# Last-layer edge convolution stage: double-buffered transposed operands, new ordering between the tensor, scalar and vector engines around the convolution banks, and fewer activation-table preloads

A Trainium2 kernel in raw Bass, reviewed for correctness before it was run.

## The reference

~~~python
import numpy as np
import jax
import jax.numpy as jnp
def _softmax(x, axis=-1):
    return jax.nn.softmax(x, axis=axis)
def _gelu(x):
    return jax.nn.gelu(x, approximate=True)
def _silu(x):
    return jax.nn.silu(x)
def _sigmoid(x):
    return jax.nn.sigmoid(x)
def _layernorm(x, axis=-1, eps=1e-05):
    m = jnp.mean(x, axis=axis, keepdims=True)
    v = jnp.var(x, axis=axis, keepdims=True)
    return (x - m) / jnp.sqrt(v + eps)
def _scatter_add(tgt, idx, src, axis=0):
    return tgt.at[idx].add(src)
def _segment_sum(src, seg, n):
    return jax.ops.segment_sum(src, seg, n)
kernel_name = 'mk_gnn_preln_d2_gnn_r64_2fb2da'
def setup_inputs(seed: int=0):
    np.random.seed(seed)
    _w = jnp.asarray
    def _rec_inputs():
        import jax
        import jax.numpy as jnp
        _gk = jax.random.key(seed)
        x = -0.0005121 + 1.001 * jax.random.normal(jax.random.fold_in(_gk, 1), (50000, 64), jnp.float32)
        src = jax.random.randint(jax.random.fold_in(_gk, 2), (25000,), 0, 50000, jnp.int32)
        dst = jnp.minimum((50000 * jax.random.uniform(jax.random.fold_in(_gk, 3), (25000,)) ** 2.0).astype(jnp.int32), 49999)
        _o = jnp.argsort(dst, stable=True)
        src = src[_o]
        dst = dst[_o]
        edge_attr_64 = -9.77346e-05 + 0.999888 * jax.random.normal(jax.random.fold_in(_gk, 12), (25000, 64), jnp.float32)
        return (x, src, dst, edge_attr_64)
    x, src, dst, edge_attr_64 = _rec_inputs()
    def _L0_gnn_setup():
        import jax, jax.numpy as jnp
        import numpy as np
        N_NODES = 50000
        N_EDGES = 9375
        D = 64
        H = 4
        L = 4
        NEG_SLOPE = 0.2
        def _gat_layer(h, src_e, dst_e, W, al, ar, b):
            fs = (h @ W).reshape(N_NODES, H, D)
            el = jnp.einsum('nhd,hd->nh', fs, al)
            er = jnp.einsum('nhd,hd->nh', fs, ar)
            e = jax.nn.leaky_relu(el[src_e] + er[dst_e], NEG_SLOPE)
            m = jax.ops.segment_max(e, dst_e, num_segments=N_NODES)
            m = jax.lax.stop_gradient(m)
            ex = jnp.exp(e - m[dst_e])
            denom = jax.ops.segment_sum(ex, dst_e, num_segments=N_NODES)
            alpha = ex / denom[dst_e]
            msg = alpha[:, :, None] * fs[src_e]
            rst = jax.ops.segment_sum(msg, dst_e, num_segments=N_NODES)
            rst = rst + b.reshape(1, H, D)
            return rst.sum(axis=1)
        key = jax.random.key(seed)
        ks = jax.random.split(key, 9)
        feat = jax.random.normal(ks[0], (N_NODES, D), dtype=jnp.float32)
        src = jax.random.randint(ks[1], (N_EDGES,), 0, N_NODES, dtype=jnp.int32)
        dst = jax.random.randint(ks[2], (N_EDGES,), 0, N_NODES, dtype=jnp.int32)
        Ws = jax.random.normal(ks[3], (L, D, H * D), dtype=jnp.float32) / np.sqrt(D)
        attn_l = jax.random.normal(ks[4], (L, H, D), dtype=jnp.float32) / np.sqrt(D)
        attn_r = jax.random.normal(ks[5], (L, H, D), dtype=jnp.float32) / np.sqrt(D)
        gat_bias = jax.random.normal(ks[6], (L, H * D), dtype=jnp.float32) * 0.02
        h_bias = jax.random.normal(ks[7], (D,), dtype=jnp.float32) * 0.02
        return {'feat': feat, 'src': src, 'dst': dst, 'Ws': Ws, 'attn_l': attn_l, 'attn_r': attn_r, 'gat_bias': gat_bias, 'h_bias': h_bias}
    _L0_gnn_all = _L0_gnn_setup()
    _L0_gnn_in = {k: v for k, v in _L0_gnn_all.items() if k in ('Ws', 'attn_l', 'attn_r', 'gat_bias', 'h_bias')}
    del _L0_gnn_all
    def _L1_gnn_setup():
        import jax, jax.numpy as jnp
        import numpy as np
        N_NODES = 50000
        N_EDGES = 12500
        ATOM_F = 64
        NBR_F = 64
        EPS = 1e-05
        def batch_norm(x, gamma, beta):
            mu = x.mean(axis=0)
            var = x.var(axis=0)
            return gamma * (x - mu) * jax.lax.rsqrt(var + EPS) + beta
        key = jax.random.key(seed)
        ks = jax.random.split(key, 8)
        d_in = 2 * ATOM_F + NBR_F
        d_out = 2 * ATOM_F
        return {'atom_in_fea': jax.random.normal(ks[0], (N_NODES, ATOM_F), dtype=jnp.float32), 'nbr_fea': jax.random.normal(ks[1], (N_EDGES, NBR_F), dtype=jnp.float32), 'edge_src': jax.random.randint(ks[2], (N_EDGES,), 0, N_NODES), 'edge_dst': jax.random.randint(ks[3], (N_EDGES,), 0, N_NODES), 'W_full': jax.random.normal(ks[4], (d_in, d_out), dtype=jnp.float32) / np.sqrt(d_in), 'b_full': jnp.zeros((d_out,), dtype=jnp.float32), 'bn1_g': jnp.ones((d_out,), dtype=jnp.float32), 'bn1_b': jnp.zeros((d_out,), dtype=jnp.float32), 'bn2_g': jnp.ones((ATOM_F,), dtype=jnp.float32), 'bn2_b': jnp.zeros((ATOM_F,), dtype=jnp.float32)}
    _L1_gnn_all = _L1_gnn_setup()
    _L1_gnn_in = {k: v for k, v in _L1_gnn_all.items() if k in ('W_full', 'b_full', 'bn1_g', 'bn1_b', 'bn2_g', 'bn2_b')}
    del _L1_gnn_all
    return {'x': x, 'src': src, 'dst': dst, 'edge_attr_64': edge_attr_64, 'L0_gnn_Ws': _L0_gnn_in['Ws'], 'L0_gnn_attn_l': _L0_gnn_in['attn_l'], 'L0_gnn_attn_r': _L0_gnn_in['attn_r'], 'L0_gnn_gat_bias': _L0_gnn_in['gat_bias'], 'L0_gnn_h_bias': _L0_gnn_in['h_bias'], 'L1_gnn_W_full': _L1_gnn_in['W_full'], 'L1_gnn_b_full': _L1_gnn_in['b_full'], 'L1_gnn_bn1_g': _L1_gnn_in['bn1_g'], 'L1_gnn_bn1_b': _L1_gnn_in['bn1_b'], 'L1_gnn_bn2_g': _L1_gnn_in['bn2_g'], 'L1_gnn_bn2_b': _L1_gnn_in['bn2_b']}
def reference(x, src, dst, edge_attr_64, L0_gnn_Ws, L0_gnn_attn_l, L0_gnn_attn_r, L0_gnn_gat_bias, L0_gnn_h_bias, L1_gnn_W_full, L1_gnn_b_full, L1_gnn_bn1_g, L1_gnn_bn1_b, L1_gnn_bn2_g, L1_gnn_bn2_b):
    import jax
    import jax.numpy as jnp
    def _L0_gnn_ref(feat, src, dst, Ws, attn_l, attn_r, gat_bias, h_bias):
        import jax, jax.numpy as jnp
        import numpy as np
        N_NODES = 50000
        N_EDGES = 9375
        D = 64
        H = 4
        L = 4
        NEG_SLOPE = 0.2
        def _gat_layer(h, src_e, dst_e, W, al, ar, b):
            fs = (h @ W).reshape(N_NODES, H, D)
            el = jnp.einsum('nhd,hd->nh', fs, al)
            er = jnp.einsum('nhd,hd->nh', fs, ar)
            e = jax.nn.leaky_relu(el[src_e] + er[dst_e], NEG_SLOPE)
            m = jax.ops.segment_max(e, dst_e, num_segments=N_NODES)
            m = jax.lax.stop_gradient(m)
            ex = jnp.exp(e - m[dst_e])
            denom = jax.ops.segment_sum(ex, dst_e, num_segments=N_NODES)
            alpha = ex / denom[dst_e]
            msg = alpha[:, :, None] * fs[src_e]
            rst = jax.ops.segment_sum(msg, dst_e, num_segments=N_NODES)
            rst = rst + b.reshape(1, H, D)
            return rst.sum(axis=1)
        loops = jnp.arange(N_NODES, dtype=src.dtype)
        src_e = jnp.concatenate([src, loops])
        dst_e = jnp.concatenate([dst, loops])
        h = feat
        for i in range(L):
            h = _gat_layer(h, src_e, dst_e, Ws[i], attn_l[i], attn_r[i], gat_bias[i])
        return h + h_bias
    def _L1_gnn_ref(atom_in_fea, nbr_fea, edge_src, edge_dst, W_full, b_full, bn1_g, bn1_b, bn2_g, bn2_b):
        import jax, jax.numpy as jnp
        import numpy as np
        N_NODES = 50000
        N_EDGES = 12500
        ATOM_F = 64
        NBR_F = 64
        EPS = 1e-05
        def batch_norm(x, gamma, beta):
            mu = x.mean(axis=0)
            var = x.var(axis=0)
            return gamma * (x - mu) * jax.lax.rsqrt(var + EPS) + beta
        atom_src = atom_in_fea[edge_src]
        atom_dst = atom_in_fea[edge_dst]
        total = jnp.concatenate([atom_src, atom_dst, nbr_fea], axis=1)
        total = batch_norm(total @ W_full + b_full, bn1_g, bn1_b)
        filter_fea, core_fea = jnp.split(total, 2, axis=1)
        nbr_msg = jax.nn.sigmoid(filter_fea) * jax.nn.softplus(core_fea)
        atom_update = jax.ops.segment_sum(nbr_msg, edge_dst, num_segments=atom_in_fea.shape[0])
        return jax.nn.softplus(atom_in_fea + batch_norm(atom_update, bn2_g, bn2_b))
    h = jnp.maximum(_layernorm(x, axis=-1), 0.0)
    x = x + _L0_gnn_ref(h, src, dst, L0_gnn_Ws, L0_gnn_attn_l, L0_gnn_attn_r, L0_gnn_gat_bias, L0_gnn_h_bias)
    h = jnp.maximum(_layernorm(x, axis=-1), 0.0)
    x = x + _L1_gnn_ref(h, edge_attr_64, src, dst, L1_gnn_W_full, L1_gnn_b_full, L1_gnn_bn1_g, L1_gnn_bn1_b, L1_gnn_bn2_g, L1_gnn_bn2_b)
    return x
_drawn_inputs = setup_inputs
def setup_inputs(seed=0):
    import zlib
    import numpy as np
    out = dict(_drawn_inputs(seed))
    spreads = {'L1_gnn_b_full': (0.0, 2.0),
     'L1_gnn_bn1_g': (1.0, 0.6),
     'L1_gnn_bn1_b': (0.0, 2.0),
     'L1_gnn_bn2_g': (1.0, 0.6),
     'L1_gnn_bn2_b': (0.0, 0.8)}
    factors = {'L0_gnn_h_bias': 28.526}
    for name, (base, spread) in spreads.items():
        noise = np.random.default_rng([zlib.crc32(name.encode()), seed]).standard_normal(out[name].shape)
        drawn = base * np.exp(spread * noise) if base else spread * noise
        out[name] = jnp.asarray(drawn.astype(out[name].dtype))
    for name, factor in factors.items():
        out[name] = (out[name] * factor).astype(out[name].dtype)
    return out
~~~

## The kernel before

This version passed the check below.

Parts that the change does not touch are left out, as marked.

~~~python
from contextlib import ExitStack
import concourse.bass as bass
from concourse import mybir
ALU = mybir.AluOpType
ACT = mybir.ActivationFunctionType
F32 = mybir.dt.float32
I32 = mybir.dt.int32
U8 = mybir.dt.uint8
BF16 = mybir.dt.bfloat16
AX_X = mybir.AxisListType.X
P = 128
D = 64
H = 4
L = 4
ROW = D + H
EDGE_W = D + 2 * H
CHAIN_W = (L - 1) * ROW
FIRST_W = CHAIN_W + 2 * H
HALF = 98
TILES = 2 * HALF
TPG = 4
GE = TPG * P
G = TILES // TPG
EP = TILES * P
CT = 7
CH = TILES // CT
CE = CT * P
Q = CH * H
NODE_T = 8
GN = NODE_T * P
NODE_T2 = 4
GN2 = NODE_T2 * P
EPS = 1e-5
SLOPE = 0.2
BIG = 1e30
FAR = 1 << 20
AHEAD = 4
ACT_TABLES = "natural_log_exp_and_others"
def at(k, back=0):
    return k + (AHEAD + 1 - back)
def pipelined(eng, stages, down=False, lead=4, slots=2):
    for i in range(G + lead):
        for lag, fn in stages:
# ... lines 44 to 54 left out
def build(nc, x, src, dst, edge_attr, Ws, attn_l, attn_r, gat_bias, h_bias, W_full, b_full,
          bn1_g, bn1_b, bn2_g, bn2_b, out):
    N = x.shape[0]
    E = src.shape[0]
    LAST_P = (N - (G - 1) * GN) // NODE_T
    LAST_E = E - (G - 1) * GE
# ... lines 61 to 64 left out
    PAD_DST = N + 1
    dram = lambda name, shape, dt=F32: nc.dram_tensor(name, shape, dt).ap()
# ... lines 67 to 74 left out
    def mem(stack, name, shape, dt=F32):
        return stack.enter_context(nc.sbuf_tensor(name, shape, dt))
    signals = []
    def sem(stack, name):
        signals.append(nc.alloc_semaphore(name=name))
        return signals[-1]
    def pool_dma_sem(name):
        return nc.alloc_semaphore(name=name)
# ... lines 83 to 89 left out
    def release_retired():
        for signal in retired:
            nc.release_semaphore(signal)
        retired.clear()
    with top:
# ... lines 95 to 131 left out
        banks = top.enter_context(nc.psum_tensor("banks", [P, 8, 512], F32))
# ... lines 133 to 135 left out
        X_SLOTS = 4
# ... lines 137 to 146 left out
        with ExitStack() as st:
# ... lines 148 to 181 left out
            WEIGHT_LOADS = 2 * (L + H + 1) + 2 + 3 + 3 + 2
            ROWS_CONVERTED, KEEP_READY, INDICES_READY, WEIGHTS_SUMMED = 1, 2, 8, 46
# ... lines 184 to 203 left out
            def _(sp):
# ... lines 205 to 225 left out
                for n, a in enumerate((attn_l, attn_r)):
                    flat = a.rearrange("l h f -> (l h f)")
                    sp.dma_start(a_raw[:, n].rearrange("p l n -> p (l n)"), lanes(flat, P)).then_inc(weights_loaded, 16)
                sp.dma_start(w_conv[:], W_full[0:P]).then_inc(weights_loaded, 16)
                for n, r in enumerate((0, D)):
                    sp.dma_start(w_conv3[r:r + D, n], W_full[P:P + D]).then_inc(weights_loaded, 16)
                for n, a in enumerate((b_full, bn1_g, bn1_b)):
                    sp.dma_start(bn_cols[:, n:n + 1], one_col(a)).then_inc(weights_loaded, 16)
# ... lines 234 to 327 left out
            def _(t):
# ... lines 329 to 336 left out
                for l in range(L):
                    t.wait_ge(dve_step, base + 8 * l)
                    t.matmul(bank[3][0:D, 0:D], w_sum[0:D, l], ident[0:D, 0:D], start=True, stop=True)
                    t.matmul(bank[3][0:D, D:2 * D], w_sum[0:D, l], chain_t[:, l], start=True, stop=True)
                    t.matmul(bank[3][0:D, 2 * D:2 * D + 1], w_sum[0:D, l], const_h[:, l:l + 1], start=True, stop=True).then_inc(pe_step, 1)
                    t.wait_ge(dve_step, base + 8 * l + 4)
                    if l < L - 1:
                        t.matmul(bank[4][0:D, 0:H], wsum_t[:, l], w_row[0:D, l, D:ROW], start=True, stop=True)
                    t.matmul(bank[4][0:D, 128:128 + ROW], chain_t[:, l + 1], w_row[0:D, l], start=True, stop=True)
                    t.matmul(bank[4][0:1, 256:256 + ROW], const_h[:, l + 1:l + 2], w_row[0:D, l], start=True, stop=True)
                    of = w_edge[:, l + 1, D + H:] if l < L - 1 else ident[0:D, 0:D]
                    t.matmul(bank[4][:, 384:384 + of.shape[-1]], c_rep[:], of, start=True, stop=True).then_inc(pe_step, 1)
        with ExitStack() as st:
            SLOTS = 4
            uses = [(G - s + SLOTS - 1) // SLOTS for s in range(SLOTS)]
            norm = mem(st, "norm", [P, 2, TPG, 2, D])
            square = mem(st, "square", [P, TPG * 2, D])
            norm_t = mem(st, "norm_t", [P, GE])
            chain_rows = mem(st, "chain_rows", [P, L - 1, TPG, ROW])
            stat = mem(st, "stat", [P, 2, 4, TPG, 2])
# ... lines 357 to 369 left out
            chain_saved = sem(st, "chain_saved")
            summed, mean, centered, squared, summed2, logged, rstd, normed, subtracted, norm_in_psum, norm_t_ready, \
                wide_ready, edges_in_psum, rows_ready, logits_ready = [
                    sem(st, f"e_{name}") for name in (
                        "summed", "mean", "centered", "squared", "summed2", "logged", "rstd", "normed", "subtracted",
                        "norm_in_psum", "norm_t_ready", "wide_ready", "edges_in_psum", "rows_ready", "logits_ready")]
            reached_ready = sem(st, "reached_ready")
            searched = sem(st, "searched")
# ... lines 378 to 383 left out
            COMPARES = 4
            pair_of = lambda k: 6 if k % 2 else 2
            LOADS_FROM, TABLES_AT, LOW_OUT_AT, LOW_IN_AT, LOW_READY = 2, CH + 4, CH + 5, CH + 6, 4
# ... lines 387 to 499 left out
            def _(s_):
                s_.preload_act_table_set(ACT_TABLES)
                for signal in (squared, logged, rstd, norm_t_ready, wide_ready, rows_ready, logits_ready):
                    s_.sem_inc(signal, AHEAD)
                def squares(k, g, s, turn):
# ... lines 505 to 512 left out
                def take(k, g, s, turn):
                    s_.wait_ge(norm_in_psum, at(k))
                    s_.wait_ge(edges_in_psum, at(k, back=1))
                    s_.activation(norm_t[:], bank[0][:], ACT.Copy).then_inc(norm_t_ready, 1)
                    s_.activation(wide[D:P, bass.ds(k * GE + 1, GE)], bank[0][D:P, :], ACT.Copy).then_inc(wide_ready, 1)
                def edge_out(k, g, s, turn):
                    tiles = bass.ds(k * TPG, TPG)
# ... lines 520 to 522 left out
                    for n in range(2):
                        last = s_.activation(chain_rows[:, :, 2 * n:2 * n + 2].rearrange("p l t w -> p t l w"),
                                             made[:, n, :, 0:CHAIN_W].rearrange("p t (l w) -> p t l w", w=ROW), ACT.Copy)
                    last.then_inc(rows_ready, 1)
                    s_.activation(edge[:, tiles, D:ROW].rearrange("p (b t) h -> p b t h", b=2), made[:, :, :, CHAIN_W:CHAIN_W + H], ACT.Copy)
                    s_.activation(self_logit[:, tiles].rearrange("p (b t) h -> p b t h", b=2), made[:, :, :, CHAIN_W + H:], ACT.Copy).then_inc(logits_ready, 1)
                pipelined(s_, ((1, squares), (1, scales), (2, edge_out), (1, take)), slots=SLOTS)
            @block.tensor
            def _(t_):
# ... lines 532 to 539 left out
                def edges(k, g, s, turn):
                    t_.wait_ge(norm_t_ready, at(k))
                    t_.wait_ge(logits_ready, at(k, back=1))
                    for t in range(TPG):
                        last = t_.matmul(bank[4 + t // 2][:, (t % 2) * FIRST_W:(t % 2 + 1) * FIRST_W], norm_t[:, t * P:(t + 1) * P], w_first[:],
                                         start=True, stop=True)
                    last.then_inc(edges_in_psum, 1)
                def search(k, g, s, turn):
# ... lines 548 to 556 left out
                def gate_ends(k, g, s, turn):
                    if k == LOW_OUT_AT:
                        t_.wait_ge(gate_own, LOW_READY)
                        for n in range(2):
                            t_.matmul(bank[1][0:1, n * Q:(n + 1) * Q], open_f[:, n, (CE - 1, 0)[n]:(CE, 1)[n]], by_head, start=True, stop=True).then_inc(low_t, 1)
                pipelined(t_, ((1, transposes), (0, search), (1, edges), (1, gate_ends)), slots=SLOTS)
        got_mem.close()
        def softmax_weights(l, alpha):
            with ExitStack() as st:
# ... lines 566 to 653 left out
                def _(s_):
                    s_.preload_act_table_set(ACT_TABLES)
                    for n in range(2):
                        for m in range(2):
                            cols = GE if m == 0 else CE - GE
                            s_.wait_ge(logit_t, 2 * n + m + 1)
                            s_.activation(logit[:, n, m * GE:m * GE + cols], bank[2 * n + m][0:Q, 0:cols], ACT.Copy).then_inc(logit_ready, 1)
                    for n in range(2):
                        s_.wait_ge(shifted, n + 1)
# ... lines 663 to 668 left out
                def _(t):
# ... lines 670 to 677 left out
                    for n in range(2):
                        t.wait_ge(scanned, 2 * n + 1)
                        t.matmul(bank[0][0:1, 0:Q], fwd[:, CE - 1:CE], by_head, start=True, stop=True).then_inc(ends_t, 1)
                        t.wait_ge(scanned, 2 * n + 2)
                        t.matmul(bank[1][0:1, 0:Q], rev[:, 0:1], by_head, start=True, stop=True).then_inc(ends_t, 1)
                        t.wait_ge(chained, n + 1)
                        t.matmul(bank[2][0:Q, 0:1], chain[:, n, 0, 0:Q], ones[0:1, 0:1], start=True, stop=True).then_inc(carry_t, 1)
                        t.matmul(bank[2][0:Q, 1:2], chain[:, n, 1, 2 * H:2 * H + Q], ones[0:1, 0:1], start=True, stop=True).then_inc(carry_t, 1)
                    t.wait_ge(alpha_q, 1)
                    for b in range(CT):
# ... lines 688 to 691 left out
        def messages(l, alpha):
            width = ROW if l < L - 1 else D
            first_row = EP if l < L - 1 else N
            with ExitStack() as st:
# ... lines 696 to 791 left out
                def _(s_):
                    s_.preload_act_table_set(ACT_TABLES)
                    for signal in (scaled_t_ready, ring_ready):
                        s_.sem_inc(signal, AHEAD)
                    def take(k, g, s, turn):
                        s_.wait_ge(scaled_in_psum, at(k))
                        s_.wait_ge(message_ready, at(k, back=2))
                        s_.activation(scaled_t[:, s, 0], bank[6 * s][:], ACT.Copy)
                        s_.activation(scaled_t[:, s, 1], bank[6 * s + 1][:], ACT.Copy).then_inc(scaled_t_ready, 1)
                    def to_ring(k, g, s, turn):
                        s_.wait_ge(summed, at(k))
                        s_.wait_ge(rows_in_psum, at(k, back=2))
                        s_.sem_inc(act_paced, 1)
                        s_.activation(ring[:, s], wide[:, bass.ds(g * GE + 1, GE)], ACT.Copy).then_inc(ring_ready, 1)
                    pipelined(s_, ((1, take), (2, to_ring)))
                @block.tensor
                def _(t_):
# ... lines 809 to 824 left out
                    def next_rows(k, g, s, turn):
                        t_.wait_ge(ring_ready, at(k))
                        t_.wait_ge(rows_ready, at(k, back=2))
                        for t in range(TPG):
                            last = t_.matmul(bank[4 + s][:, t * width:(t + 1) * width], ring[:, s, t * P:(t + 1) * P], w_row[:, l, 0:width],
                                             start=True, stop=True)
                        last.then_inc(rows_in_psum, 1)
                    pipelined(t_, ((1, transpose), (2, message), (3, next_rows)))
        def spread(l):
            with ExitStack() as st:
                SLOTS = 4
# ... lines 836 to 879 left out
                def _(sp):
# ... lines 881 to 898 left out
                    for s in range(2):
                        sp.sem_inc(x1_saved[s], 16)
                    pipelined(sp, ((0, load), (4, some(save_nodes)), (0, some(load_nodes))), down=True, slots=SLOTS)
                    for s in range(2):
                        sp.wait_ge(x1_saved[s], 32 * ((groups - s + 1) // 2) + 16)
                @block.tensor
                def _(t_):
                    for signal in (through, dst_in_psum):
                        t_.sem_inc(signal, AHEAD)
                    def weights(k, g, s, turn):
                        t_.wait_ge(spread_out, at(k, back=2))
                        t_.matmul(bank[s % 2][0:D], w_row[:, l, 0:D], wide[:, bass.ds(g * GE + 1, GE)], start=True, stop=True).then_inc(through, 1)
                    def dst_side(k, g, s, turn):
                        t_.wait_ge(wide_ready, at(k))
                        t_.wait_ge(self_ready, at(k, back=2))
                        for t in range(TPG):
                            here = wide[:, g * GE + 1 + t * P:g * GE + 1 + (t + 1) * P]
                            last = t_.matmul(bank[2 + s % 2][:, t * EDGE_W:(t + 1) * EDGE_W], here, w_edge_full[:, l + 1],
                                             start=True, stop=True)
                        last.then_inc(dst_in_psum, 1)
                    def n_transposes(k, g, s, turn):
# ... lines 920 to 924 left out
                    def n_outs(k, g, s, turn):
                        t_.wait_ge(n_t_ready, at(k))
                        t_.wait_ge(x1_ready, at(k, back=1))
                        for j in range(NODE_T2):
                            last = t_.matmul(bank[5][:, j * D:(j + 1) * D], n_norm_t[:, j * P:(j + 1) * P], w_node[:], start=True, stop=True)
                        last.then_inc(n_out, 1)
                    for signal in (n_in_psum, n_out):
                        t_.sem_inc(signal, AHEAD)
                    pipelined(t_, ((4, some(n_outs)), (0, weights), (3, some(n_transposes)), (2, dst_side)), down=True, slots=SLOTS)
                @block.vector
                def _(v):
# ... lines 936 to 983 left out
                    pipelined(v, ((3, some(n_normalize)), (1, end), (4, some(n_finish)), (1, back), (3, combine), (2, some(n_variance)),
                                  (1, some(n_sum)), (1, some(n_center))), down=True, slots=SLOTS)
                @block.scalar
                def _(s_):
                    s_.preload_act_table_set(ACT_TABLES)
                    s_.sem_inc(wide_ready, AHEAD)
                    def finish(k, g, s, turn):
                        s_.wait_ge(spread_out, at(k))
                        s_.sem_inc(act_paced, 1)
                        s_.activation(wide[D:P, bass.ds(g * GE + 1, GE)], h_new[:, s % 2], ACT.Copy).then_inc(wide_ready, 1)
                    def n_squares(k, g, s, turn):
                        s_.wait_ge(n_centered, at(k))
# ... lines 996 to 1002 left out
                    def n_take(k, g, s, turn):
                        s_.wait_ge(n_in_psum, at(k))
                        s_.wait_ge(n_out, at(k, back=1))
                        s_.activation(n_norm_t[:], bank[4][0:D + 1, :], ACT.Copy).then_inc(n_t_ready, 1)
                    for signal in (n_squared, n_logged, n_rstd, n_t_ready):
                        s_.sem_inc(signal, AHEAD)
                    pipelined(s_, ((1, finish), (3, some(n_take)), (2, some(n_scales)), (1, some(n_squares))), down=True, slots=SLOTS)
        def attention_step(l):
            with ExitStack() as st:
# ... lines 1012 to 1019 left out
                retire_signals()
        retire_signals()
        first_mem.close()
        for l in range(L):
            attention_step(l)
        layer_mem.close()
        bn_scale = mem(top, "bn_scale", [P, 2])
        with ExitStack() as st:
            l = L - 1
            keep = mem(st, "keep_last", [D, 2, GE], U8)
            h_new = mem(st, "h_new_last", [D, 2, GE])
            h_full = mem(st, "h_full_last", [D, 2, GE])
            x_again = mem(st, "x_last", [P, 2, TPG, D])
            norm = mem(st, "norm_last", [P, 2, TPG, 2, D])
            square = mem(st, "square_last", [P, TPG * 2 * D])
            norm_t = mem(st, "norm_t_last", [P, GE])
            attr = mem(st, "attr", [P, 2, TPG, D])
            attr_t = mem(st, "attr_t", [P, 2 * P])
            center_of = mem(st, "center_of", [D, D])
            stat = mem(st, "stat_last", [P, 2, 4, 2 * TPG])
            logs = mem(st, "logs_last", [P, 2 * TPG])
            conv_stat = mem(st, "conv_stat", [P, G, 6])
            moments = mem(st, "moments", [P, 4])
            keep_in = [sem(st, f"keep_last_in{s}") for s in range(2)]
            x_in = [sem(st, f"x_last_in{s}") for s in range(2)]
            attr_in = [sem(st, f"attr_in{s}") for s in range(2)]
            gathered = [pool_dma_sem(f"x1_gathered{s}") for s in range(2)]
            through, ended_ready, spread_out, full_ready, full_t, centered, squared, summed2, rstd_ready, \
                norm_ready, norm_in_psum, attr_in_psum, norm_t_ready, conv_ready, conv_kept, conv_counted, mid_taken = [
                    sem(st, f"{name}_last") for name in (
                        "through", "ended_ready", "spread_out", "full_ready", "full_t", "centered", "squared",
                        "summed2", "rstd_ready", "norm_ready", "norm_in_psum", "attr_in_psum", "norm_t_ready",
                        "conv_ready", "conv_kept", "conv_counted", "mid_taken")]
            center_set = sem(st, "center_set")
            own = sem(st, "own_last")
# ... lines 1055 to 1060 left out
            LEAD = 8
# ... lines 1062 to 1076 left out
            def _(sp):
# ... lines 1078 to 1085 left out
                def load_attr(k, g, s, turn):
# ... lines 1087 to 1096 left out
                    sp.dma_start(attr[:, s], edge_attr[bass.ds(g * GE, GE)].rearrange("(t p) f -> p t f", p=P)).then_inc(attr_in[s], 16)
                pipelined(sp, ((0, load), (2, load_x), (4, load_attr)), down=True, lead=LEAD)
            @block.tensor
            def _(t_):
                for signal in (through, full_t, norm_in_psum, attr_in_psum, conv_ready):
                    t_.sem_inc(signal, AHEAD)
                t_.wait_ge(center_set, 1)
                def weights(k, g, s, turn):
                    t_.wait_ge(spread_out, at(k, back=2))
                    t_.matmul(bank[s][0:D], w_row[:, l, 0:D], wide[:, bass.ds(g * GE + 1, GE)], start=True, stop=True).then_inc(through, 1)
                def to_edges(k, g, s, turn):
                    t_.wait_ge(x_in[s], turn * 16 + 16)
                    t_.wait_ge(mid_taken, at(k, back=1))
                    t_.sem_inc(pe_paced, 1)
                    t_.matmul(bank[2][:, 0:TPG * D], ident[:], x_again[:, s].rearrange("p t f -> p (t f)"), start=True, stop=False)
                    t_.wait_ge(full_ready, at(k))
                    for t in range(TPG):
                        last = t_.matmul(bank[2][:, t * D:(t + 1) * D], h_full[:, s, t * P:(t + 1) * P], center_of[:], start=False, stop=t == TPG - 1)
                    last.then_inc(full_t, 1)
                def transposes(k, g, s, turn):
                    t_.wait_ge(norm_ready, at(k))
                    t_.wait_ge(norm_t_ready, at(k, back=1))
                    for t in range(TPG):
                        last = t_.transpose(bank[4][:, t * P:(t + 1) * P], norm[:, s, t].rearrange("p e f -> p (e f)"), ident[:])
                    last.then_inc(norm_in_psum, 1)
                    if isinstance(k, int):
                        t_.wait_ge(attr_in[s], 16 * (turn + (1 if s else 2)))
                    else:
                        t_.wait_ge(attr_in[s], turn * 16 + (16 if s else 32))
                        t_.sem_inc(pe_paced, 1)
                    for a in range(2):
                        last = t_.transpose(bank[3][:, a * P:(a + 1) * P], attr[:, s, 2 * a:2 * a + 2].rearrange("p t f -> p (t f)"), ident[:])
                    last.then_inc(attr_in_psum, 1)
                def convolve(k, g, s, turn):
                    t_.wait_ge(norm_t_ready, at(k))
                    t_.wait_ge(conv_counted, at(k, back=2))
                    t_.matmul(bank[5 + s][:], w_conv[:], norm_t[:], start=True, stop=False)
                    for b in range(2):
                        last = t_.matmul(bank[5 + s].rearrange("p (a b q) -> p b a q", b=2, q=P)[:, b], w_conv3[:, b], attr_t[:],
                                         start=False, stop=b == 1)
                    last.then_inc(conv_ready, 1)
                pipelined(t_, ((0, weights), (5, transposes), (6, convolve), (2, to_edges)), down=True, lead=LEAD)
            @block.vector
            def _(v):
                for signal in (ended_ready, spread_out, centered, summed2, norm_ready, conv_counted):
                    v.sem_inc(signal, AHEAD)
                v.memset(h_new[:, 1, 0:1], 0.0).then_inc(sp_paced, 1)
                v.tensor_scalar(center_of[:], ident[0:D, 0:D], -1.0 / D, None, ALU.add).then_inc(center_set, 1)
                v.memset(attr[:], 0.0).then_inc(zeroed, 1)
                def end(k, g, s, turn):
                    v.wait_ge(keep_in[s], turn * 16 + 16)
                    v.wait_ge(through, at(k))
                    v.scalar_tensor_tensor(out=bank[s][0:D], in0=keep[:, s], scalar=0.0, in1=bank[s][0:D],
                                           op0=ALU.is_equal, op1=ALU.mult).then_inc(ended_ready, 1)
# ... lines 1151 to 1161 left out
                    v.sem_inc(sp_paced, 1)
                    v.tensor_reduce(total, here, AX_X, ALU.add).then_inc(own, 1)
                    v.wait_ge(own, k + 1)
                    v.scalar_tensor_tensor(out=norm[:, s, :, 0], in0=inner(total, [P, TPG, D]), scalar=-1.0 / D,
                                           in1=here, op0=ALU.mult, op1=ALU.add).then_inc(centered, 1)
                def variance(k, g, s, turn):
                    v.wait_ge(squared, at(k))
                    v.tensor_reduce(stat[:, s, 2], square[:].rearrange("p (t f) -> p t f", f=D), AX_X, ALU.add).then_inc(summed2, 1)
                def normalize(k, g, s, turn):
                    v.wait_ge(rstd_ready, at(k))
                    part = norm[:, s].rearrange("p t e f -> p (t e) f")
                    v.scalar_tensor_tensor(out=part, in0=part, scalar=0.0, in1=inner(stat[:, s, 3], [P, 2 * TPG, D]),
                                           op0=ALU.max, op1=ALU.mult).then_inc(norm_ready, 1)
                def count_in(k, g, s, turn):
                    used = LAST_E if isinstance(k, int) and k == 0 else GE
                    v.wait_ge(conv_kept, at(k))
                    v.sem_inc(sp_paced, 1)
                    v.bn_stats(conv_stat[:, bass.ds(g, 1)].rearrange("p a n -> p (a n)"), bank[5 + s][:, 0:used]).then_inc(conv_counted, 1)
                pipelined(v, ((5, normalize), (1, end), (1, back), (4, variance), (3, center), (7, count_in)), down=True, lead=LEAD)
                count = [G]
                def link(ins):
                    count[0] += 1
                    ins.then_inc(own, 1)
                    v.wait_ge(own, count[0])
                v.wait_ge(conv_counted, at(G - 1))
                link(v.bn_aggr(moments[:, 0:2], conv_stat[:]))
                v.sem_inc(summed2, 1)
                v.wait_ge(rstd_ready, at(G))
                link(v.tensor_tensor(bn_scale[:, 0:1], moments[:, 3:4], bn_cols[:, 1:2], ALU.mult))
                link(v.tensor_tensor(bn_scale[:, 1:2], moments[:, 0:1], bn_cols[:, 0:1], ALU.add))
                link(v.tensor_tensor(bn_scale[:, 1:2], bn_scale[:, 1:2], bn_scale[:, 0:1], ALU.mult))
                link(v.tensor_tensor(bn_scale[:, 1:2], bn_cols[:, 2:3], bn_scale[:, 1:2], ALU.subtract))
                link(v.tensor_scalar(bn_scale[0:D], bn_scale[0:D], -1.0, None, ALU.mult))
            @block.scalar
            def _(s_):
                s_.preload_act_table_set(ACT_TABLES)
                for signal in (full_ready, mid_taken, squared, rstd_ready, norm_t_ready, conv_kept):
                    s_.sem_inc(signal, AHEAD)
                def finish(k, g, s, turn):
                    s_.wait_ge(spread_out, at(k))
                    s_.wait_ge(full_t, at(k, back=2))
                    s_.activation(h_full[:, s], h_new[:, s], ACT.Identity, bias=const_h[:, L:L + 1]).then_inc(full_ready, 1)
                def take_mid(k, g, s, turn):
                    s_.wait_ge(full_t, at(k))
                    s_.wait_ge(norm_in_psum, at(k, back=2))
                    s_.activation(norm[:, s, :, 1], bank[2][:, 0:TPG * D].rearrange("p (t f) -> p t f", f=D), ACT.Copy).then_inc(mid_taken, 1)
                def squares(k, g, s, turn):
                    s_.wait_ge(mid_taken, at(k))
                    s_.wait_ge(centered, at(k))
                    s_.wait_ge(summed2, at(k, back=1))
                    s_.activation(square[:], norm[:, s].rearrange("p t e f -> p (t e f)"), ACT.Square).then_inc(squared, 1)
                def rstd(k, g, s, turn):
                    s_.wait_ge(summed2, at(k))
                    s_.activation(logs[:], stat[:, s, 2], ACT.Ln, bias=eps[:], scale=1.0 / D).then_inc(act_own, 1)
                    s_.wait_ge(act_own, k + 1)
                    s_.activation(stat[:, s, 3], logs[:], ACT.Exp, scale=-0.5).then_inc(rstd_ready, 1)
                def take(k, g, s, turn):
                    s_.wait_ge(norm_in_psum, at(k))
                    s_.wait_ge(conv_ready, at(k, back=1))
                    s_.activation(norm_t[:], bank[4][:], ACT.Copy)
                    s_.wait_ge(attr_in_psum, at(k))
                    s_.activation(attr_t[:], bank[3][:, 0:2 * P], ACT.Copy).then_inc(norm_t_ready, 1)
                def keep_conv(k, g, s, turn):
                    s_.wait_ge(conv_ready, at(k))
                    s_.sem_inc(act_paced, 1)
                    s_.activation(wide[:, bass.ds(g * GE + 1, GE)], bank[5 + s][:], ACT.Identity, bias=bn_cols[:, 0:1]).then_inc(conv_kept, 1)
                pipelined(s_, ((1, finish), (4, rstd), (3, take_mid), (3, squares), (5, take), (6, keep_conv)), down=True, lead=LEAD)
                s_.wait_ge(summed2, at(G))
                s_.activation(moments[:, 2:3], moments[:, 1:2], ACT.Ln, bias=eps[:]).then_inc(act_own, 1)
                s_.wait_ge(act_own, G + 1)
                s_.activation(moments[:, 3:4], moments[:, 2:3], ACT.Exp, scale=-0.5).then_inc(rstd_ready, 1)
        upd_scale = mem(top, "upd_scale", [D, 2])
        affine = mem(top, "affine", [P, 2])
        center_mat = mem(top, "center_mat", [P, P])
        with ExitStack() as st:
            SLOTS = 4
            keep = mem(st, "keep_conv", [D, SLOTS, GE], U8)
# ... lines 1239 to 1275 left out
            def _(pool):
                pool.sem_inc(rows_free, AHEAD)
                for k in range(G):
                    s = k % SLOTS
                    if k >= 2:
                        pool.wait_ge(scattered[k % 2], 16 * TPG * (k // 2))
                        pool.sem_inc(rows_free, 1)
                    pool.wait_ge(upd_ready, at(k))
                    pool.wait_ge(x1_in[s], 16 * (k // SLOTS + 1))
                    for t in range(TPG):
                        tile = TPG * k + t
                        pool.indirect_dma_start(
                            out=node_rows, out_offset=bass.IndirectOffsetOnAxis(ap=scatter_row[:, tile:tile + 1], axis=0),
                            in_=rows[:, s, t], in_offset=None, bounds_check=N - 1, oob_is_err=False,
                        ).then_inc(scattered[k % 2], 16)
                pool.wait_ge(scattered[0], 16 * TPG * (G // 2 + 1))
                pool.wait_ge(scattered[1], 16 * TPG * (G // 2))
            @block.scalar
            def _(s_):
                s_.preload_act_table_set(ACT_TABLES)
                for signal in (arg_ready, exped, logged, gate_ready, upd_ready):
                    s_.sem_inc(signal, AHEAD)
                def norm1(k, g, s, turn):
                    s_.wait_ge(message_ready, at(k, back=4))
                    s_.sem_inc(act_paced, 1)
                    here = wide[:, bass.ds(g * GE + 1, GE)]
                    s_.activation(arg[:, s], here, ACT.Identity, bias=bn_scale[:, 1:2], scale=bn_scale[:, 0:1])
                    s_.activation(soft[:, s], here, ACT.Abs, bias=bn_scale[:, 1:2], scale=bn_scale[:, 0:1]).then_inc(arg_ready, 1)
                def exponential(k, g, s, turn):
                    s_.wait_ge(arg_ready, at(k))
                    s_.activation(soft[:, s], soft[:, s], ACT.Exp, scale=-1.0).then_inc(exped, 1)
                def logarithm(k, g, s, turn):
                    s_.wait_ge(exped, at(k))
                    s_.activation(soft[:, s], soft[:, s], ACT.Ln, bias=1.0).then_inc(logged, 1)
                def sigmoid(k, g, s, turn):
# ... lines 1311 to 1313 left out
                def take_updates(k, g, s, turn):
                    s_.wait_ge(upd_in_psum, at(k))
                    s_.wait_ge(rows_free, at(k, back=4))
                    s_.sem_inc(act_paced, 1)
                    s_.activation(rows[:, s, :, D:2 * D], bank[2 + s % 2][:, 0:TPG * D].rearrange("p (t f) -> p t f", f=D), ACT.Copy).then_inc(upd_ready, 1)
                pipelined(s_, ((0, norm1), (1, sigmoid), (0, exponential), (0, logarithm), (2, take_updates)), lead=3, slots=SLOTS)
                s_.wait_ge(moments_ready, 1)
# ... lines 1321 to 1383 left out
        with ExitStack() as st:
            SLOTS, OUT_SLOTS, LEAD = 8, 4, 8
# ... lines 1386 to 1424 left out
            def _(t_):
# ... lines 1426 to 1435 left out
                def rows(k, g, s, turn):
# ... lines 1437 to 1439 left out
                    for j in range(NODE_T):
                        last = t_.matmul(bank[2 * (k % 3) + 2 + j // TPG][:, (j % TPG) * P:(j % TPG + 1) * P],
                                         nodes_t[:, s % 2, j // TPG, (j % TPG) * P:(j % TPG + 1) * P], center_mat[:], start=True, stop=True)
                    last.then_inc(n_out, 1)
                pipelined(t_, ((2, transposes), (3, rows)), lead=LEAD, slots=SLOTS)
# ... lines 1445 to 1458 left out
                    v.scalar_tensor_tensor(out=halves(n_norm[:, s % OUT_SLOTS]), in0=made(k)[:, :, :, 0:D], scalar=0.0,
                                           in1=inner(n_stat[:, s % OUT_SLOTS, 1].rearrange("p (b t) -> p b t", b=2), [P, 2, TPG, D]),
                                           op0=ALU.max, op1=ALU.mult).then_inc(n_normed, 1)
                def argument(k, g, s, turn):
                    v.wait_ge(n_normed, at(k))
                    v.tensor_tensor(halves(n_norm[:, s % OUT_SLOTS]), halves(n_norm[:, s % OUT_SLOTS]), made(k)[:, :, :, D:2 * D], ALU.add).then_inc(n_arg, 1)
                def finish(k, g, s, turn):
                    v.wait_ge(n_logged, at(k))
                    v.scalar_tensor_tensor(out=n_soft[:, s % OUT_SLOTS], in0=n_norm[:, s % OUT_SLOTS], scalar=0.0, in1=n_soft[:, s % OUT_SLOTS], op0=ALU.max, op1=ALU.add).then_inc(n_larger, 1)
                def add_x1(k, g, s, turn):
                    v.wait_ge(n_larger, at(k))
                    v.tensor_tensor(n_soft[:, s % OUT_SLOTS], n_soft[:, s % OUT_SLOTS], nodes[:, s, :, 0:D], ALU.add).then_inc(n_ready, 1)
                pipelined(v, ((5, normalize), (5, argument), (2, take2), (4, variance), (6, finish), (6, add_x1)), lead=LEAD, slots=SLOTS)
            @block.scalar
            def _(s_):
                s_.preload_act_table_set(ACT_TABLES)
                for signal in (n_taken, n_squared, n_log, n_rstd, n_abs, n_exped, n_logged):
                    s_.sem_inc(signal, AHEAD)
                def take(k, g, s, turn):
                    s_.wait_ge(n_in_psum, at(k))
                    s_.wait_ge(n_out, at(k, back=2))
                    s_.activation(nodes_t[:, s % 2, 0], bank[0][:], ACT.Identity, bias=affine[:, 1:2], scale=affine[:, 0:1]).then_inc(n_taken, 1)
                def squares(k, g, s, turn):
                    s_.wait_ge(n_out, at(k))
                    s_.wait_ge(stored[s % OUT_SLOTS], store_of(s, turn))
                    s_.activation(halves(n_soft[:, s % OUT_SLOTS]), made(k)[:, :, :, 0:D], ACT.Square).then_inc(n_squared, 1)
                def rstd(k, g, s, turn):
                    s_.wait_ge(n_summed2, at(k))
                    s_.activation(n_logs[:], n_stat[:, s % OUT_SLOTS, 0], ACT.Ln, bias=eps[:], scale=1.0 / D).then_inc(n_log, 1)
                    s_.wait_ge(n_log, at(k))
                    s_.activation(n_stat[:, s % OUT_SLOTS, 1], n_logs[:], ACT.Exp, scale=-0.5).then_inc(n_rstd, 1)
# ... lines 1490 to 1498 left out
_INS = ("x", "src", "dst", "edge_attr_64", "L0_gnn_Ws", "L0_gnn_attn_l", "L0_gnn_attn_r", "L0_gnn_gat_bias",
        "L0_gnn_h_bias", "L1_gnn_W_full", "L1_gnn_b_full", "L1_gnn_bn1_g", "L1_gnn_bn1_b", "L1_gnn_bn2_g",
        "L1_gnn_bn2_b")
def kernel(**inputs):
    import numpy as np
    import concourse.bacc as bacc
    from concourse.bass_utils import run_bass_kernel_spmd
    nc = bacc.Bacc("TRN2", target_bir_lowering=False, num_devices=1)
    arrays, args = {}, []
    for name in _INS:
        a = np.ascontiguousarray(inputs[name])
        arrays[f"in_{name}_dram"] = a
        args.append(nc.dram_tensor(f"in_{name}_dram", a.shape, mybir.dt.from_np(a.dtype), kind="ExternalInput").ap())
    args.append(nc.dram_tensor("out_0_dram", inputs["x"].shape, F32, kind="ExternalOutput").ap())
# ... lines 1513 to 1516 left out
~~~

## The change

The change loosens the pipeline that feeds the edge convolution. `norm_t` and `attr_t` get two slots each, so the scalar engine can copy one group's transposes while the tensor engine still convolves the previous group. The batch statistics start as soon as the convolution is in PSUM instead of after the scalar engine has saved it, and the tensor engine waits for both consumers before it reuses a bank. Three later blocks drop their activation-table preload, because earlier blocks already select the same set.

~~~diff
--- before.py
+++ after.py
@@ -1031,11 +1031,11 @@
             h_full = mem(st, "h_full_last", [D, 2, GE])
             x_again = mem(st, "x_last", [P, 2, TPG, D])
             norm = mem(st, "norm_last", [P, 2, TPG, 2, D])
             square = mem(st, "square_last", [P, TPG * 2 * D])
-            norm_t = mem(st, "norm_t_last", [P, GE])
+            norm_t = mem(st, "norm_t_last", [P, 2, GE])
             attr = mem(st, "attr", [P, 2, TPG, D])
-            attr_t = mem(st, "attr_t", [P, 2 * P])
+            attr_t = mem(st, "attr_t", [P, 2, 2 * P])
             center_of = mem(st, "center_of", [D, D])
             stat = mem(st, "stat_last", [P, 2, 4, 2 * TPG])
             logs = mem(st, "logs_last", [P, 2 * TPG])
             conv_stat = mem(st, "conv_stat", [P, G, 6])
@@ -1129,11 +1129,12 @@
                     last.then_inc(attr_in_psum, 1)
                 def convolve(k, g, s, turn):
                     t_.wait_ge(norm_t_ready, at(k))
                     t_.wait_ge(conv_counted, at(k, back=2))
-                    t_.matmul(bank[5 + s][:], w_conv[:], norm_t[:], start=True, stop=False)
+                    t_.wait_ge(conv_kept, at(k, back=2))
+                    t_.matmul(bank[5 + s][:], w_conv[:], norm_t[:, s], start=True, stop=False)
                     for b in range(2):
-                        last = t_.matmul(bank[5 + s].rearrange("p (a b q) -> p b a q", b=2, q=P)[:, b], w_conv3[:, b], attr_t[:],
+                        last = t_.matmul(bank[5 + s].rearrange("p (a b q) -> p b a q", b=2, q=P)[:, b], w_conv3[:, b], attr_t[:, s],
                                          start=False, stop=b == 1)
                     last.then_inc(conv_ready, 1)
                 pipelined(t_, ((0, weights), (5, transposes), (6, convolve), (2, to_edges)), down=True, lead=LEAD)
             @block.vector
@@ -1173,9 +1174,9 @@
                     v.scalar_tensor_tensor(out=part, in0=part, scalar=0.0, in1=inner(stat[:, s, 3], [P, 2 * TPG, D]),
                                            op0=ALU.max, op1=ALU.mult).then_inc(norm_ready, 1)
                 def count_in(k, g, s, turn):
                     used = LAST_E if isinstance(k, int) and k == 0 else GE
-                    v.wait_ge(conv_kept, at(k))
+                    v.wait_ge(conv_ready, at(k))
                     v.sem_inc(sp_paced, 1)
                     v.bn_stats(conv_stat[:, bass.ds(g, 1)].rearrange("p a n -> p (a n)"), bank[5 + s][:, 0:used]).then_inc(conv_counted, 1)
                 pipelined(v, ((5, normalize), (1, end), (1, back), (4, variance), (3, center), (7, count_in)), down=True, lead=LEAD)
                 count = [G]
@@ -1193,9 +1194,8 @@
                 link(v.tensor_tensor(bn_scale[:, 1:2], bn_cols[:, 2:3], bn_scale[:, 1:2], ALU.subtract))
                 link(v.tensor_scalar(bn_scale[0:D], bn_scale[0:D], -1.0, None, ALU.mult))
             @block.scalar
             def _(s_):
-                s_.preload_act_table_set(ACT_TABLES)
                 for signal in (full_ready, mid_taken, squared, rstd_ready, norm_t_ready, conv_kept):
                     s_.sem_inc(signal, AHEAD)
                 def finish(k, g, s, turn):
                     s_.wait_ge(spread_out, at(k))
@@ -1216,12 +1216,12 @@
                     s_.wait_ge(act_own, k + 1)
                     s_.activation(stat[:, s, 3], logs[:], ACT.Exp, scale=-0.5).then_inc(rstd_ready, 1)
                 def take(k, g, s, turn):
                     s_.wait_ge(norm_in_psum, at(k))
-                    s_.wait_ge(conv_ready, at(k, back=1))
-                    s_.activation(norm_t[:], bank[4][:], ACT.Copy)
+                    s_.wait_ge(conv_ready, at(k, back=2))
+                    s_.activation(norm_t[:, s], bank[4][:], ACT.Copy)
                     s_.wait_ge(attr_in_psum, at(k))
-                    s_.activation(attr_t[:], bank[3][:, 0:2 * P], ACT.Copy).then_inc(norm_t_ready, 1)
+                    s_.activation(attr_t[:, s], bank[3][:, 0:2 * P], ACT.Copy).then_inc(norm_t_ready, 1)
                 def keep_conv(k, g, s, turn):
                     s_.wait_ge(conv_ready, at(k))
                     s_.sem_inc(act_paced, 1)
                     s_.activation(wide[:, bass.ds(g * GE + 1, GE)], bank[5 + s][:], ACT.Identity, bias=bn_cols[:, 0:1]).then_inc(conv_kept, 1)
@@ -1291,9 +1291,8 @@
                 pool.wait_ge(scattered[0], 16 * TPG * (G // 2 + 1))
                 pool.wait_ge(scattered[1], 16 * TPG * (G // 2))
             @block.scalar
             def _(s_):
-                s_.preload_act_table_set(ACT_TABLES)
                 for signal in (arg_ready, exped, logged, gate_ready, upd_ready):
                     s_.sem_inc(signal, AHEAD)
                 def norm1(k, g, s, turn):
                     s_.wait_ge(message_ready, at(k, back=4))
@@ -1470,9 +1469,8 @@
                     v.tensor_tensor(n_soft[:, s % OUT_SLOTS], n_soft[:, s % OUT_SLOTS], nodes[:, s, :, 0:D], ALU.add).then_inc(n_ready, 1)
                 pipelined(v, ((5, normalize), (5, argument), (2, take2), (4, variance), (6, finish), (6, add_x1)), lead=LEAD, slots=SLOTS)
             @block.scalar
             def _(s_):
-                s_.preload_act_table_set(ACT_TABLES)
                 for signal in (n_taken, n_squared, n_log, n_rstd, n_abs, n_exped, n_logged):
                     s_.sem_inc(signal, AHEAD)
                 def take(k, g, s, turn):
                     s_.wait_ge(n_in_psum, at(k))
~~~

## The check

The check is the build for the chip, then a run in the instruction-level simulator with its race detector on. The run must end, and the outputs must be finite and agree with the reference within bounds. The ways it can end:

A. it passes
B. a data race: two accesses to the same memory (SBUF, PSUM or DRAM) that nothing orders, a PSUM bank conflict among them
C. a semaphore race: a wait that different increments can meet, or an increment or clear that is not ordered with a wait and can change what the wait sees
D. deadlock or hang: instructions wait on each other for ever, whether the build finds the cycle, the simulator stops, or the run times out
E. NaN or inf turns up in an output or on the way
F. wrong values: finite, but they differ from the reference by more than the check allows
G. a read of memory that was never written or still holds another tile's data, or an access out of bounds
H. the build refuses the kernel: no space, an operand or instruction that the hardware rules do not allow, or a check of the builder such as low-precision accumulation
I. the chip stops the program with an error

## The review, before the run

**Operand slots: safe.** `take(k)` writes `norm_t[:, s]` and `attr_t[:, s]` after `s_.wait_ge(conv_ready, at(k, back=2))`. With `AHEAD = 4` the threshold is k+3. Groups 0 and 1 pass on the initial 4, and group 2 needs 5, so convolution 0 is done. The slot is `k % 2`, so that convolution was its last reader. `convolve(k)` reads after `norm_t_ready` reaches `at(k)`. That increment sits on the second copy, and the first copy precedes it on the same engine.

**Banks 3 and 4: safe.** `transposes(k)` still waits `norm_t_ready` at `back=1`. Running the scalar engine further ahead cannot let the tensor engine overwrite a transpose that has not been copied.

**Bank reuse by the tensor engine: safe.** `convolve(k)` rewrites `bank[5 + s]`, which group k-2 used last. Its readers are `keep_conv(k-2)` and `count_in(k-2)`. Waits on `conv_kept` and `conv_counted` at `back=2` cover both. The explicit `conv_kept` wait is now needed, because `conv_counted` no longer implies it.

**Deadlock: none found.** In trip i the tensor engine runs `convolve(i-6)` and needs `conv_kept(i-8)`, which the scalar engine issues in trip i-2. `count_in(k)` depends only on `conv_ready(k)`. The old chain already contained these dependencies, and the rest are looser.

**Semaphores: safe.** `conv_kept` is raised only by the scalar engine, in order, with the same 4 at the start. Three waits before one instruction already occur in `squares`. The tail is unchanged: `summed2` reaches 4+G+1, which is `at(G)`.

**Space and shapes: low risk.** The growth is 2 KiB plus 1 KiB per partition, after `layer_mem.close()`. `norm_t[:, s]` and `attr_t[:, s]` have the old operand shapes. `s` already indexes `bank[5 + s]`.

**Activation tables: low risk.** Earlier scalar blocks preload the same set, and the functions used here are unchanged. The Trainium skill's page "ScalarE: Activation LUTs" says a compiler pass places a load before any activation that needs one. A different choice of set would cost time, not correctness.

**Least trusted: the two readers of `bank[5 + s]`.** `keep_conv(k)` on the scalar engine reads `bank[5 + s][:]` after `conv_ready` reaches `at(k)`. `count_in(k)` on the vector engine reads `bank[5 + s][:, 0:used]` and now waits for that same value. Before, it waited for `conv_kept`, so the two reads could not overlap.

Now no semaphore orders them in either direction. Take k=2, s=0: both engines wait for `conv_ready >= 7`. The last matmul raises it, and both may start on bank 5, all 128 partitions and therefore all four quadrants. The lags of 6 and 7 only set each engine's own program order. The vector engine can arrive early or late, so overlap is permitted in each of the 49 groups.

Neither access writes the bank, so an ordinary read/write race test would be satisfied. PSUM has a stricter rule. The Trainium skill's page "PSUM — Partial Sum Buffer" says two engines may not access the same bank and quadrant together. It reports that a ScalarE read against a VectorE read raised the collision error in every execute measured, with colliding reads mostly returning wrong data.

Elsewhere the visible code avoids such a pair. In the last block's `take` the scalar engine reads `bank[0]`, while the vector counterpart is a separate `take2`. `made(k)` is read by the vector engine's `normalize` only after the `n_rstd` chain that follows `squares`. The removed wait was the only protection here. The open question is whether the detector counts two reads as a bank conflict.

**Numerics: unchanged.** The statistics come from the same PSUM values, and the bias is still added in `bn_scale`.

Chances: A 33%, B 58%, C 2%, D 2%, E 1%, F 1%, G 1%, H 1%, I 1%.

Forecast: B

## The result

The version failed with a data race.

~~~text
PsumBankConflict: PSUM bank conflict (core 0): DVE READ(banks) and the earlier Activation READ(banks) both use PSUM bank 5, partitions 0-31, and nothing orders them: the earlier instruction is Activation instruction #1625 and engine DVE is only synchronized with Activation instructions through #1624. Two engines may not access one 2048-byte PSUM bank within the same 32-partition quadrant at the same time, reads included and whether or not their bytes overlap (here partitions 0-127 on Activation and 0-127 on DVE): the bank is one single-ported RAM per partition and the hardware does not arbitrate. On trn2 the NEFF runs to completion and NRT reports TRAINIUM_NC_ERROR_TYPE_PSUM_COLLISION (NRT_EXEC_COMPLETED_WITH_ERR, code 1004), a colliding read can return corrupted data and a colliding Activation or DVE write is mostly dropped; measured for every pairing of a PE write, an Activation read or write and a DVE read or write in one block, clean across quadrants and across banks. Order the two with a semaphore wait, or put them on different banks. (neuron-cc's scheduler fences such pairs, in a pass concourse does not run; Tile serializes the accesses to each PSUM bank.)
Prior Instruction I-29529 : ACT Activation out=[dt.float32@wide_set+24577:[[25089, 128], [1, 512]]] in=[dt.float32@banks_set+2560:[[4096, 128], [1, 512]], dt.float32@bn_cols_set:[[5, 128], [1, 1]], 1, 0] func=ActivationFunctionType.Identity  update:S[conv_kept_last]++1
Current Instruction I-28551 : DVE BNStats out=[dt.float32@conv_stat_set+288:[[294, 128], [1, 6]]] in=[dt.float32@banks_set+2560:[[4096, 128], [1, 424]]]  update:S[conv_counted_last]++1
~~~

## The repair

A later version passed the same check. Against the failing version:

~~~diff
--- before.py
+++ after.py
@@ -1124,19 +1124,18 @@
                     else:
                         t_.wait_ge(attr_in[s], turn * 16 + (16 if s else 32))
                         t_.sem_inc(pe_paced, 1)
                     for a in range(2):
                         last = t_.transpose(bank[3][:, a * P:(a + 1) * P], attr[:, s, 2 * a:2 * a + 2].rearrange("p t f -> p (t f)"), ident[:])
                     last.then_inc(attr_in_psum, 1)
                 def convolve(k, g, s, turn):
                     t_.wait_ge(norm_t_ready, at(k))
                     t_.wait_ge(conv_counted, at(k, back=2))
-                    t_.wait_ge(conv_kept, at(k, back=2))
                     t_.matmul(bank[5 + s][:], w_conv[:], norm_t[:, s], start=True, stop=False)
                     for b in range(2):
                         last = t_.matmul(bank[5 + s].rearrange("p (a b q) -> p b a q", b=2, q=P)[:, b], w_conv3[:, b], attr_t[:, s],
                                          start=False, stop=b == 1)
                     last.then_inc(conv_ready, 1)
                 pipelined(t_, ((0, weights), (5, transposes), (6, convolve), (2, to_edges)), down=True, lead=LEAD)
             @block.vector
             def _(v):
                 for signal in (ended_ready, spread_out, centered, summed2, norm_ready, conv_counted):
@@ -1169,19 +1168,19 @@
                     v.wait_ge(squared, at(k))
                     v.tensor_reduce(stat[:, s, 2], square[:].rearrange("p (t f) -> p t f", f=D), AX_X, ALU.add).then_inc(summed2, 1)
                 def normalize(k, g, s, turn):
                     v.wait_ge(rstd_ready, at(k))
                     part = norm[:, s].rearrange("p t e f -> p (t e) f")
                     v.scalar_tensor_tensor(out=part, in0=part, scalar=0.0, in1=inner(stat[:, s, 3], [P, 2 * TPG, D]),
                                            op0=ALU.max, op1=ALU.mult).then_inc(norm_ready, 1)
                 def count_in(k, g, s, turn):
                     used = LAST_E if isinstance(k, int) and k == 0 else GE
-                    v.wait_ge(conv_ready, at(k))
+                    v.wait_ge(conv_kept, at(k))
                     v.sem_inc(sp_paced, 1)
                     v.bn_stats(conv_stat[:, bass.ds(g, 1)].rearrange("p a n -> p (a n)"), bank[5 + s][:, 0:used]).then_inc(conv_counted, 1)
                 pipelined(v, ((5, normalize), (1, end), (1, back), (4, variance), (3, center), (7, count_in)), down=True, lead=LEAD)
                 count = [G]
                 def link(ins):
                     count[0] += 1
                     ins.then_inc(own, 1)
                     v.wait_ge(own, count[0])
                 v.wait_ge(conv_counted, at(G - 1))
~~~

## Which parts matter

Each of these was run through the same check:

- only the part of the repair at lines 1133 to 1133 (from `t_.wait_ge(conv_kept, at(k, back=2))`) of the failing version: failed with a data race, as before
- only the part of the repair at lines 1178 to 1178 (from `v.wait_ge(conv_ready, at(k))`) of the failing version: passed the check

## Why

**The lines.** The fault is the new wait in `count_in`, `v.wait_ge(conv_ready, at(k))`. It replaced `v.wait_ge(conv_kept, at(k))`. `keep_conv` on the scalar engine already waits `s_.wait_ge(conv_ready, at(k))` and then reads `bank[5 + s][:]`. After the change, `bn_stats` on the vector engine reads `bank[5 + s][:, 0:used]` after the same semaphore value. Neither engine waits for the other.

**Which trip.** The offsets in the message identify the group.
- Input `banks_set+2560` is 5 × 512, so it is bank 5 and `s` is 0.
- Output `wide_set+24577` is `g * GE + 1` with `GE` = 512, so `g` is 48.
- Output `conv_stat_set+288` is 48 × 6, so `g` is 48 there too.
- The vector read covers 424 columns, which is `LAST_E` = 25000 − 48 × 512. `count_in` uses `LAST_E` only for `k == 0`.

`G` is 196 / 4 = 49 and the loop runs downward, so this is the first group, `k` = 0.

**Order of events.** `conv_ready` starts at 4 from the `AHEAD` increments. The last matmul of `convolve(0)` raises it to 5, which is `at(0)`. That single increment releases both readers. The scalar read is Activation instruction #1625, and the message says the vector engine is synchronized only through #1624. Its completion signal is `conv_kept_last`, which the vector engine no longer waits for. The checker counts the pair although both only read, because two engines may not use one bank and quadrant at once. Both accesses cover partitions 0-127, so every quadrant is shared.

**Why the old code passed.** `count_in(k)` waited for `conv_kept`, which `keep_conv(k)` raises when its read completes. The two reads ran one after the other.

**What repairs it.** Restoring `v.wait_ge(conv_kept, at(k))` is the cure. Run alone, that part passed. It puts a real order between the reads and so does more than quiet the check. The price is that the statistics again start after the scalar copy.

Removing `t_.wait_ge(conv_kept, at(k, back=2))` from `convolve` is not part of the cure. Run alone, it still failed with a data race. That wait orders the tensor engine's rewrite of the bank after `keep_conv(k-2)`. By the printed lags, `norm_t_ready` at `at(k)` already implies the same: `take(k)` runs in trip k+5 of the scalar engine, after `keep_conv(k-2)` in trip k+4. Once `count_in` waits for `conv_kept` again, `conv_counted` at `back=2` implies it too, so the extra wait is redundant. Both removing it and keeping it passed.

**What has nothing to do with it.** The two-slot `norm_t` and `attr_t`, the looser `conv_ready` wait in `take`, and the three dropped table preloads all remain in the version that passed.

**What is not settled.** The message reports one pair, at `k` = 0. The same code serves every group, so the other 48 should show the same gap, on bank 5 or 6. That is read from the code and not run. The result of the part that still failed is given only as a data race, so which pair it named is not shown.

## On a chip

Yes, when the two reads overlap in time. The Trainium skill's page "PSUM — Partial Sum Buffer" reports that a ScalarE read and a VectorE read on one bank and quadrant raised the collision error in every execute measured, with much of the colliding data wrong, and the tool message names status 1004. Nothing shown measures this kernel's own timing on a chip.

## The review in hindsight

The forecast was right, and the cause named was the one the tool reported. The deciding step was listing both readers of `bank[5 + s]` and noticing that each now waits for the same value: "Now no semaphore orders them in either direction." The review then applied the PSUM rule on reads against reads instead of stopping at the fact that neither access writes.

It worked the example at `k` = 2, while the tool reported `k` = 0. The argument is the same for both.

One supporting remark was weaker than it sounded. "Elsewhere the visible code avoids such a pair" cites `take2`, whose body is not printed, so the bank it reads could not be checked. The conclusion did not depend on that remark.

The review called the `conv_kept` wait in `convolve` "now needed". It is right that `conv_counted` no longer implied it, but `norm_t_ready` at `at(k)` still did, through the scalar engine's program order, so the wait was a harmless extra. The partial run does not settle this, because the two reads race with or without that wait.

## What to carry to other kernels

When a consumer's wait is moved from another consumer's completion to the producer's, list every engine that reads the same PSUM bank and find what still orders them. Two reads by ScalarE and VectorE of one bank and quadrant need a semaphore between them, even though neither writes. Guarding the producer's next write against both readers, as the added wait in `convolve` did, does not order the readers against each other.
